# A change to a kernel

A Trainium2 kernel in raw Bass. Each change is traced through the code before it is run; then its result is given, and at the end why.

## The inputs

The reference program's inputs, by name, type and shape:

~~~text
L0_attn_x: float32 [1, 2048, 256]
L0_attn_w_qkv: float32 [768, 256]
L0_attn_w_out: float32 [256, 256]
L0_ffn_rg_w: float32 [16, 256]
L0_ffn_ru_w: float32 [16, 256]
L0_ffn_extra_scale: float32 [16]
L0_ffn_extra_bias: float32 [16]
L0_ffn_Wg: float32 [16, 176, 256]
L0_ffn_Wu: float32 [16, 176, 256]
L0_ffn_Wd: float32 [16, 256, 176]
L0_ffn_Sg: float32 [352, 256]
L0_ffn_Su: float32 [352, 256]
L0_ffn_Sd: float32 [256, 352]
L0_c: float32 [1, 256]
L0_wmod: float32 [256, 1536]
~~~

## The kernel

This version passes the check below. Parts that the changes do not touch are left out, as marked.

~~~python
from contextlib import ExitStack
import concourse.bass as bass
from concourse import mybir
P = 128
S_LEN, D = 2048, 256
HEADS, DH = 16, 16
CH = 64
KD = D // P
TILES = S_LEN // P
GROUPS = TILES // 2
NE, TOPK, FI = 16, 4, 176
FH = FI // 2
# ... lines 13 to 18 left out
MASKS = 2 * (CH - 1)
WIN = 3 * CH
CAP = S_LEN + P
# ... lines 22 to 28 stand in the diff
L1_OPS, L2_OPS = 16, 15
R_OPS, P_OPS = 24, 5
LD = 13 * 16
F32 = mybir.dt.float32
F32R = mybir.dt.float32r
U32 = mybir.dt.uint32
# ... lines 35 to 38 left out
def plain(eng):
    eng.nop(nofuse=True)
def for_tiles(eng, body):
    for t in range(4):
        body(t, t, t // 2, 0)
    with eng.Fori(1, TILES // 4 - 1) as i:
        for t in range(4):
            body(4 * i + t, t, 2 * i + t // 2, i)
    last = TILES // 4 - 1
    for t in range(4):
# ... lines 49 to 60 stand in the diff
    def __init__(self, eng, sem, base):
        self.eng, self.sem, self.base, self.k = eng, sem, base, 0
    def mark(self, ins):
        ins.then_inc(self.sem, 1)
        self.k += 1
        return self
    def wait(self, is_plain=False):
        self.eng.wait_ge(self.sem, self.base + self.k)
        if is_plain:
            plain(self.eng)
# ... lines 71 to 75 left out
def inverse_std(eng, ch, mv, nw, rs, nm):
    v, y, a, b = [nw[:, i, :] for i in range(4)]
    ch.mark(eng.tensor_scalar(v, mv[:, :, 1], EPS, None, ALU.add)).wait()
    ch.mark(eng.tensor_scalar(y.bitcast(I32), v.bitcast(I32), -0.5, float(0x5F3759DF), ALU.mult, ALU.add)).wait()
    for i in range(3):
        ch.mark(eng.scalar_tensor_tensor(out=a, in0=y, scalar=-0.5, in1=y, op0=ALU.mult, op1=ALU.mult)).wait()
        ch.mark(eng.tensor_tensor(b, a, v, ALU.mult)).wait()
        to = rs[:, :] if i == 2 else y
        ch.mark(eng.scalar_tensor_tensor(out=to, in0=b, scalar=1.5, in1=y, op0=ALU.add, op1=ALU.mult)).wait()
    ch.mark(eng.scalar_tensor_tensor(out=nm[:, :], in0=mv[:, :, 0], scalar=-1.0, in1=rs[:, :], op0=ALU.mult, op1=ALU.mult))
# ... lines 86 to 96 left out
def project_qkv(nc, A, T, ctx, own):
    def sb(name, shape, dt=F32):
        return ctx.enter_context(nc.sbuf_tensor(name, shape, dt))
    def pb(name, shape):
        return ctx.enter_context(nc.psum_tensor(name, shape, F32))
    def sem(name):
        return own.enter_context(nc.semaphore(name))
    def sems(name, n):
        return [sem(f"{name}{i}") for i in range(n)]
# ... lines 106 to 136 left out
    c_ld, wm_ld, w_ld, k_ld, e_ld = sem("c_ld"), sems("wm_ld", 2), sem("w_ld"), sem("k_ld"), sem("e_ld")
    c_exp, c_dve, c_col_done = sem("c_exp"), sem("c_dve"), sem("c_col_done")
    mod_mm, mod_cp, gate_dve = sem("mod_mm"), sem("mod_cp"), sem("gate_dve")
    w_hi, w_lo, wo_dve, wo_hi, wo_lo, cst = [sem(x) for x in ("w_hi", "w_lo", "wo_dve", "wo_hi", "wo_lo", "cst")]
    pre_pool, kv_st, z_set, z_st = sem("pre_pool"), sem("kv_st"), sem("z_set"), sem("z_st")
    xin_ld = sems("xin_ld", 2)
    ln1_dve, ln1_act, ln1_mod, h1_ready = [sem(x) for x in ("ln1_dve", "ln1_act", "ln1_mod", "h1_ready")]
    th1_mm, hT_hi, hT_lo, carry = sem("th1_mm"), sem("hT_hi"), sem("hT_lo"), sem("carry")
    qk_mm, qk_hi, qk_lo, qk_st, qk0_ld = [sem(x) for x in ("qk_mm", "qk_hi", "qk_lo", "qk_st", "qk0_ld")]
    v_mm, v_ev = sem("v_mm"), sem("v_ev")
# ... lines 147 to 159 stand in the diff
        def load_in(tiles, par):
            for j, n in enumerate(tiles):
                for c in range(2):
                    src = x_t[n, c] if not isinstance(n, int) or n >= 0 else (A["x"][0:CH, :], x_t[TILES - 1, 0])[c]
                    eng.dma_start(x_in[c * CH:(c + 1) * CH, par, j, :], src).then_inc(xin_ld[par], 16)
        load_in((-1, -1), 1)
        eng.dma_start(wmod[:, :, 0:2 * D], A["wmod"][:, :, 0:2 * D]).then_inc(wm_ld[0], 16)
        load_in((0, 1), 0)
        eng.dma_start(ident[:, :], A["ident"]).then_inc(k_ld, 16)
        eng.dma_start(tri_raw[:, :, :], A["tris"]).then_inc(k_ld, 16)
        eng.dma_start(mk_raw[:, :, :], A["masks"]).then_inc(k_ld, 16)
# ... lines 171 to 184 stand in the diff
                          q_ev[:, :, :, :].rearrange("p l m (j x) -> p (l m j) x", j=2).bitcast(F32)).then_inc(qk_st, 16)
            eng.dma_start(k_scr[g].rearrange("l m p x -> p l m x"), k_ev[:, :, :, :].bitcast(F32)).then_inc(qk_st, 16)
        for_groups(eng, group)
        eng.wait_ge(kv_st, 16 * GROUPS)
        eng.wait_ge(qk_st, 32 * GROUPS)
# ... lines 190 to 194 left out
    def _(eng):
# ... lines 196 to 204 left out
        def normalise_x(g, par):
            eng.wait_ge(ln1_dve, L1_OPS * (g + 2))
            if runs(g, 0):
                eng.wait_ge(ln1_mod, g + 1)
            for j in range(2):
                eng.activation(xn[:, j, :], x_in[:, par, j, :], ACT.Identity, bias=ln_nm[:, j:j + 1],
                               scale=ln_rs[:, j:j + 1]).then_inc(ln1_act, 1)
        def h_hi(g, par, tiles):
            eng.wait_ge(th1_mm, g + 2)
            if runs(g, 1):
                eng.wait_ge(carry, g)
# ... lines 216 to 218 left out
            for j in tiles:
                eng.activation(hT[:, par, :, 0, :, CH * (1 + j):CH * (2 + j)], v[:, j], ACT.Copy).then_inc(hT_hi, 1)
        normalise_x(-1, 1)
        normalise_x(0, 0)
# ... lines 223 to 226 left out
        normalise_x(1, 1)
        def group(g, u, i):
            for j, ev in enumerate((q_ev, q_ev, k_ev, k_ev)):
                if j == 0 and runs(g, 1):
# ... lines 231 to 240 stand in the diff
                eng.activation(VW[:, bass.ds(2 * g + j, 1), :, 0:2 * DH].rearrange("p o h (w d) -> p (o w) h d", w=2),
                               VB[j][:, :].rearrange("p (w h d) -> p w h d", w=2, h=HEADS), ACT.Copy).then_inc(v_ev, 1)
            if isinstance(g, int) and g == 1:
                eng.wait_ge(wo_dve, KD)
                eng.activation(wo_hl[:, :, 0, :], w_raw[:, :, 3 * D:4 * D], ACT.Copy).then_inc(wo_hi, 1)
        for_groups(eng, group)
    @block.gpsimd
    def _(eng):
        eng.memset(kval[:, :, :].bitcast(F32), 0.0).then_inc(pre_pool, 1)
        eng.wait_ge(pre_pool, 1)
        eng.memset(kval[:, 0, 0:CH].bitcast(F32), -BIG).then_inc(pre_pool, 1)
        eng.wait_ge(pre_pool, 2)
        def modulate(g):
            eng.wait_ge(ln1_act, 2 * g + 4)
            if runs(g, 0):
                eng.wait_ge(h1_ready, g + 1)
            eng.tensor_tensor(h_t[:, :, :], xn[:, :, :], mod[:, 1:2, :].broadcast_to([P, 2, D]), ALU.mult).then_inc(ln1_mod, 1)
# ... lines 258 to 261 left out
        def carry_on(g, par):
            eng.wait_ge(hT_lo, 2 * g + 1)
            if runs(g, 2):
                eng.wait_ge(v_mm, 2 * g - 2)
# ... lines 266 to 272 stand in the diff
        carry_on(0, 0)
        modulate(1)
        def group(g, u, i):
            if runs(g, 0, GROUPS - 2):
                carry_on(g + 1, 1 - u)
            if runs(g, 0, GROUPS - 3):
# ... lines 279 to 283 left out
        for i in range(2):
            eng.memset(Q2[i][VALID:VALID + 1, :, :, :, 0:CH].bitcast(F32), 1.0).then_inc(pre_pool, 1)
# ... lines 286 to 290 left out
    def _(eng):
# ... lines 292 to 298 left out
        ch.mark(eng.tensor_tensor(c_tmp[:, 3, :], c_in[:, :], c_tmp[:, 2, :], ALU.mult)).wait()
        for k in range(KD):
            eng.tensor_scalar(c_col[:, k, :], ones_f[:, :], c_tmp[:, 3, k:k + 1], None, ALU.mult).then_inc(c_col_done, 1)
        def stats(g, par, count):
            ch = Chain(eng, ln1_dve, L1_OPS * (g + 1))
            eng.wait_ge(xin_ld[par], 64 * count)
            if runs(g, 0):
                eng.wait_ge(ln1_act, 2 * g + 2)
                ch.wait()
            plain(eng)
            for j in range(2):
                ch.mark(eng.bn_stats(ln_st[:, j, :], x_in[:, par, j, :]))
            ch.wait(True)
            for j in range(2):
                ch.mark(eng.bn_aggr(ln_mv[:, j, :], ln_st[:, j, :]))
            ch.wait()
            inverse_std(eng, ch, ln_mv, ln_nw, ln_rs, ln_nm)
            assert ch.k == L1_OPS
# ... lines 317 to 325 left out
        eng.tensor_scalar(mod[:, 0, :], QB[0][:, 0:D], 1.0, None, ALU.mult).then_inc(mod_cp, 1)
# ... lines 327 to 333 left out
        eng.tensor_scalar(mod[:, 2, :], VB[0][:, D:2 * D], 1.0, None, ALU.mult).then_inc(mod_cp, 1)
        eng.tensor_scalar(mod[:, 3, :], VB[1][:, 0:D], 1.0, None, ALU.add).then_inc(mod_cp, 1)
        for i, raw in enumerate((VB[0][:, 0:D], VB[1][:, D:2 * D])):
# ... lines 337 to 339 left out
            ch.mark(eng.tensor_scalar(g_tmp[:, 2, :], raw, -1.0, 0.25, ALU.mult, ALU.max))
            ch.mark(eng.tensor_scalar(g_tmp[:, 1, :], raw, 0.0, 2.0, ALU.is_ge, ALU.mult)).wait()
            ch.mark(eng.tensor_tensor(g_tmp[:, 0, :], raw, g_tmp[:, 2, :], ALU.max)).wait()
            eng.scalar_tensor_tensor(out=(gate_a[:, :], T["gb"][:, :])[i], in0=g_tmp[:, 1, :], scalar=-1.0,
                                     in1=g_tmp[:, 0, :], op0=ALU.add, op1=ALU.mult).then_inc(gate_dve, 2)
        def constants_and_out_weights():
            eng.wait_ge(gate_dve, 5)
            for k in range(KD):
                eng.tensor_tensor(w_raw[:, k, 3 * D:4 * D], w_raw[:, k, 3 * D:4 * D], gate_a[:, :], ALU.mult).then_inc(wo_dve, 1)
# ... lines 349 to 356 left out
            eng.wait_ge(e_ld, 64)
            eng.tensor_copy(r_hl[:, :, 0, :], r_raw[:, :, :]).then_inc(cst, 1)
# ... lines 359 to 376 stand in the diff
        def modulation(b, bank):
            for k in range(KD):
# ... lines 379 to 401 left out
        def group(g, u, i):
            eng.wait_ge(hT_lo, 2 * g + 3)
            eng.wait_ge(carry, g + 1)
# ... lines 405 to 430 left out
def attention_and_routing(nc, A, T, ctx, own):
    def sb(name, shape, dt=F32):
        return ctx.enter_context(nc.sbuf_tensor(name, shape, dt))
    def pb(name, shape):
        return ctx.enter_context(nc.psum_tensor(name, shape, F32))
    def sem(name):
        return own.enter_context(nc.semaphore(name))
    def sems(name, n):
        return [sem(f"{name}{i}") for i in range(n)]
# ... lines 440 to 474 left out
    first, xres_ld, qk_ld = sem("first"), sems("xres_ld", 4), sem("qk_ld")
# ... lines 476 to 480 left out
    th2_mm, h2T_hi, h2T_lo = sem("th2_mm"), sem("h2T_hi"), sem("h2T_lo")
    x1_st, h2_st, disp = sems("x1_st", 4), sems("h2_st", 4), sems("disp", 4)
    r_mm, r_act, r_dve, rank_mm, p_dve = [sem(x) for x in ("r_mm", "r_act", "r_dve", "rank_mm", "p_dve")]
# ... lines 484 to 486 left out
    LAST = TILES - 1
    @block.sync
    def _(eng):
# ... lines 490 to 531 left out
        for t in range(4):
            eng.wait_ge(x1_st[t], 16 * (TILES // 4) + 16)
            eng.wait_ge(h2_st[t], 16 * (TILES // 4) + 16)
            eng.wait_ge(disp[t], 16 * TOPK * (TILES // 4) + 16)
    @block.scalar
    def _(eng):
        def max_out(n, e, p2):
            eng.wait_ge(mt_mm, n + 1)
            if runs(n, 2):
                eng.wait_ge(mm_ld[p2], 16 * e)
            eng.activation(mT[:, p2, :], Y[0:HEADS, 0:P], ACT.Copy).then_inc(mt_cp, 1)
        def o_hi(m):
            eng.wait_ge(to_mm, m + 1)
            eng.activation(oT[:, 0, :, :], Y[:, 0:D].rearrange("p (k x) -> p k x", k=KD), ACT.Copy).then_inc(oT_hi, 1)
# ... lines 546 to 551 left out
        def h2_hi(m, tm):
            eng.wait_ge(th2_mm, m + 1)
            eng.activation(h2T[:, tm, 0, :, :], X[:, 0:D].rearrange("p (k x) -> p k x", k=KD), ACT.Copy).then_inc(h2T_hi, 1)
        def router_exp(g, part):
            if part == 0:
                eng.wait_ge(r_mm, g + 1)
                v = X[:, 0:4 * NE].rearrange("p (a u x) -> p a u x", a=2, u=2)
                if runs(g, 1):
                    eng.wait_ge(r_dve, R_OPS * g)
                eng.activation(rt[:, 0, :, :], v[:, :, 0, :], ACT.Exp, scale=-1.0).then_inc(r_act, 1)
            else:
                eng.wait_ge(r_dve, R_OPS * g + 7)
                eng.activation(rt[:, 6, :, :], rt[:, 5, :, :], ACT.Exp).then_inc(r_act, 1)
# ... lines 565 to 589 stand in the diff
        router_exp(GROUPS - 1, 1)
    @block.gpsimd
    def _(eng):
# ... lines 593 to 596 left out
        def modulate(m, tm, im):
# ... lines 598 to 600 left out
            eng.tensor_tensor(h2t[:, :], xn2[:, :], mod[:, 3, :], ALU.mult).then_inc(ln2_mod, 1)
            eng.wait_ge(ln2_mod, m + 1)
            if runs(m, 4):
                eng.wait_ge(th2_mm, m - 2)
                eng.wait_ge(h2_st[tm], 16 * im + 16)
                eng.wait_ge(disp[tm], 16 * TOPK * im + 16)
            eng.tensor_tensor(h2[:, tm, :], h2t[:, :], mod[:, 2, :], ALU.add).then_inc(h2_ready, 1)
        def dispatch(g, t, par):
            eng.wait_ge(p_dve, P_OPS * g + 4)
            plain(eng)
            for k in range(TOPK):
                eng.indirect_dma_start(T["xs_scr"], bass.IndirectOffsetOnAxis(ap=slot_u[:, par, t % 2, k:k + 1], axis=0),
# ... lines 613 to 626 left out
    def _(eng):
# ... lines 628 to 657 left out
        def stats(m, tm):
            ch = Chain(eng, ln2_dve, L2_OPS * m + 1)
            if runs(m, 1):
                eng.wait_ge(ln2_act, m)
            ch.wait(True)
            ch.mark(eng.bn_stats(ln_st[:, :], x1[:, tm, :])).wait(True)
            ch.mark(eng.bn_aggr(ln_mv[:, 0, :], ln_st[:, :])).wait()
            inverse_std(eng, ch, ln_mv, ln_nw, ln_rs, ln_nm)
            assert ch.k == L2_OPS - 1
        def h2_lo(m, tm):
            eng.wait_ge(h2T_hi, m + 1)
            eng.tensor_tensor(h2T[:, tm, 1, :, :], X[:, 0:D].rearrange("p (k x) -> p k x", k=KD),
                              f(h2T[:, tm, 0, :, :]), ALU.subtract).then_inc(h2T_lo, 1)
        def b3(ap):
            return ap.unsqueeze(2).broadcast_to([P, 2, NE])
        def route_scores(g):
            c = Chain(eng, r_dve, R_OPS * g)
            v = X[:, 0:4 * NE].rearrange("p (a u x) -> p a u x", a=2, u=2)
            eng.wait_ge(r_act, 2 * g + 1)
            c.mark(eng.tensor_scalar(rt[:, 1, :, :], rt[:, 0, :, :], 1.0, None, ALU.add)).wait()
            c.mark(eng.reciprocal(rt[:, 2, :, :], rt[:, 1, :, :])).wait()
            c.mark(eng.tensor_tensor(rt[:, 3, :, :], v[:, :, 0, :], rt[:, 2, :, :], ALU.mult)).wait()
            c.mark(eng.tensor_tensor(rt[:, 4, :, :], v[:, :, 1, :], rt[:, 3, :, :], ALU.mult)).wait()
            c.mark(eng.scalar_tensor_tensor(out=rt[:, 9, :, :], in0=rt[:, 4, :, :], scalar=-1.0, in1=rt[:, 4, :, :],
                                            op0=ALU.mult, op1=ALU.max)).wait()
            c.mark(eng.tensor_reduce(r_sm[:, 0, :], rt[:, 9, :, :], AX.X, ALU.max, negate=True)).wait()
            c.mark(eng.tensor_tensor(rt[:, 5, :, :], rt[:, 9, :, :], b3(r_sm[:, 0, :]), ALU.add))
            assert c.k == 7
        def route(g, par):
# ... lines 687 to 704 left out
            c.mark(eng.tensor_tensor(ohw[:, :, :, :], onehot[:, par], rt[:, 4, :, :].unsqueeze(2).broadcast_to([P, 2, TOPK, NE]),
                                     ALU.mult)).wait()
# ... lines 707 to 713 left out
            assert c.k == R_OPS - 7
        def place(g, n, par, prev):
            c = Chain(eng, p_dve, P_OPS * g)
            eng.wait_ge(rank_mm, g + 1)
            v = X[:, 0:2 * NE].rearrange("p (a x) -> p a x", a=2)
            c.mark(eng.tensor_tensor(rank_f[:, :, :], v, iota_e[:, 1:2, :].broadcast_to([P, 2, NE]), ALU.add)).wait()
            c.mark(eng.tensor_tensor(ohs[:, :, :, :], onehot[:, par], rank_f[:, :, :].unsqueeze(2).broadcast_to([P, 2, TOPK, NE]),
                                     ALU.mult)).wait()
            c.mark(eng.tensor_reduce(pk[:, par, :, TOPK:2 * TOPK], ohs[:, :, :, :], AX.X, ALU.add)).wait()
            if prev is not None:
                for t, count in prev:
                    eng.wait_ge(disp[t], count + 16)
            c.mark(eng.tensor_copy(slot_u[:, par, :, :], pk[:, par, :, TOPK:2 * TOPK]))
            c.mark(eng.tensor_scalar(pack[:, bass.ds(n, 2), :], pk[:, par], 1.0, None, ALU.mult)).wait()
            assert c.k == P_OPS
        eng.memset(msum[:, 0, 0, :].bitcast(F32), 0.0).then_inc(first, 1)
        for q in range(4):
            row_max(0, 0, q)
        def tile(n, t, e, i):
            m, tm, im, p2 = n - 1, (t - 1) % 4, i if t else i - 1, (t + 1) % 2
            if runs(n, 1):
                normalise(m)
            if runs(n, 0, TILES - 2):
# ... lines 737 to 766 stand in the diff
        route(GROUPS - 1, 1)
        place(GROUPS - 1, TILES - 2, 1, [(2, 64 * im), (3, 64 * im)])
        eng.wait_ge(cnt_mm, 1)
        eng.tensor_copy(T["count"][:, :], X[:, 0:NE]).then_inc(cnt_cp, 1)
    @block.tensor
    def _(eng):
        def keys(par, head, j):
            return K2[par][:, head, CH * j:CH * (j + 2)]
# ... lines 775 to 795 left out
        def weigh(n, q):
            eng.wait_ge(exp_done, 4 * n + q + 1)
            for hh in range(4):
                head = 4 * q + hh
                mm = eng.matmul(O[:, head // 8, (head % 8) * VC:(head % 8 + 1) * VC], prob[:, q, hh * P:(hh + 1) * P],
                                VW[:, bass.ds(n, 1), head, :].rearrange("p o x -> p (o x)"), start=True, stop=True)
            mm.then_inc(pv_mm, 1)
# ... lines 803 to 814 left out
        def transpose_h2(m, tm):
            eng.wait_ge(h2_ready, m + 1)
            for k in range(KD):
                mm = eng.transpose(X[:, k * P:(k + 1) * P], h2[:, tm, k * P:(k + 1) * P], ident[:, :])
            mm.then_inc(th2_mm, 1)
        def router(g, t0):
            eng.wait_ge(h2T_lo, 2 * g + 2)
# ... lines 822 to 826 left out
        def ranks(g, par):
            eng.wait_ge(r_dve, R_OPS * g + R_OPS)
            for a in range(2):
                eng.matmul(X[:, a * NE:(a + 1) * NE], tri[:, 0, :], mask_e[:, par, a, :], start=True, stop=False)
                mm = eng.matmul(X[:, a * NE:(a + 1) * NE], tri[:, 1, :], msum[:, par, a, :], start=False, stop=True)
            mm.then_inc(rank_mm, 1)
# ... lines 833 to 835 left out
        scores(1, 1, 0, 0)
        def tile(n, t, e, i):
# ... lines 838 to 849 stand in the diff
                scores(n1, j1, par1, 1)
            if runs(n, 1):
# ... lines 852 to 857 stand in the diff
            weigh(n, 0)
            if runs(n, 1):
# ... lines 860 to 863 left out
            weigh(n, 1)
            if more:
# ... lines 866 to 889 stand in the diff
        transpose_h2(LAST, 3)
        router(GROUPS - 1, 2)
        eng.wait_ge(r_dve, R_OPS * (GROUPS - 1) + 5)
        ranks(GROUPS - 1, 1)
        eng.wait_ge(p_dve, P_OPS * (GROUPS - 1) + 1)
        eng.matmul(X[:, 0:NE], tri[:, 1, :], msum[:, 0, 0, :], start=True, stop=True).then_inc(cnt_mm, 1)
def experts_and_output(nc, A, T, out, ctx, own):
    def sb(name, shape, dt=F32):
        return ctx.enter_context(nc.sbuf_tensor(name, shape, dt))
    def pb(name, shape):
        return ctx.enter_context(nc.psum_tensor(name, shape, F32))
    def sem(name):
        return own.enter_context(nc.semaphore(name))
    def sems(name, n):
        return [sem(f"{name}{i}") for i in range(n)]
    ident, iota_e, pack, count, gb = T["ident"], T["iota_e"], T["pack"], T["count"], T["gb"]
    xs, ys = T["xs_scr"], T["ys_scr"]
    NS = STEPS_RUN
    gu_raw = sb("gu_raw", [P, NE, KD, 2 * FI])
    dn_raw = sb("dn_raw", [FH, NE, 2, D])
    gu_hl = sb("gu_hl", [P, RING, KD, 2, 2 * FI], F32R)
    dn_hl = sb("dn_hl", [FH, RING, 2, 2, D], F32R)
# ... lines 912 to 922 left out
    g_oh = sb("g_oh", [P, TILES, TOPK, NE])
    g_sh = sb("g_sh", [P, TILES, TOPK])
    g_row = sb("g_row", [P, TILES, TOPK])
    g_idx = sb("g_idx", [P, TILES, TOPK], U32)
# ... lines 927 to 929 left out
    h_act = sb("h_act", [P, 2, SH_I])
    aT = sb("aT", [FH, 2, 2, 4, P], F32R)
# ... lines 932 to 941 stand in the diff
    YP = [pb(f"YP{i}", [P, 512]) for i in range(2)]
    cst_ld, sh_ld, wq_ld = sem("cst_ld"), sem("sh_ld"), sems("wq_ld", 4)
    tb, col_mm, step_tab, g_tab = sem("tb"), sem("col_mm"), sem("step_tab"), sem("g_tab")
    pad_st, sh_split = sem("pad_st"), sem("sh_split")
    first_hi, first_lo, w_split = sem("first_hi"), sem("first_lo"), sem("w_split")
    xs_ld = sems("xs_ld", 4)
    xt_mm, xT_hi2, xT_lo2 = sem("xt_mm"), sem("xT_hi2"), sem("xT_lo2")
    gu_mm, silu, gated = sem("gu_mm"), sem("silu"), sem("gated")
# ... lines 950 to 956 stand in the diff
    @block.sync
    def _(eng):
# ... lines 959 to 962 left out
        with eng.Fori(0, NE // 4) as i:
            for e in range(4):
                row = eng.value_load(pad_i[0:1, 0, bass.ds(4 * i + e, 1)], min_val=0, max_val=NE * CAP)
                eng.dma_start(xs[bass.ds(row, P), :], T["zeros"][:, :]).then_inc(pad_st, 16)
        eng.wait_ge(step_tab, 1)
        eng.wait_ge(pad_st, 16 * NE)
        def load_x(w, t):
            if runs(w, 4):
                eng.wait_ge(xt_mm, w - 3)
            row = eng.value_load(step_i[0:1, 0, bass.ds(w, 1)], min_val=0, max_val=NE * CAP)
            eng.dma_start(x_st[:, t, :], xs[bass.ds(row, P), :]).then_inc(xs_ld[t], 16)
        def store_y(w, t):
            eng.wait_ge(y_out, w + 1)
            plain(eng)
# ... lines 977 to 983 stand in the diff
                load_x(w + 4, t)
            else:
                load_h2(w + 4 - NS, t)
        def load_h2(n, t):
            eng.wait_ge(xt_mm, NS + n - 3)
            plain(eng)
            eng.dma_start(x_st[:, t, :], T["h2_scr"][n]).then_inc(xs_ld[t], 16)
        for_steps(eng, step, NS)
        store_y(NS - 2, 2)
        store_y(NS - 1, 3)
        def load_x1(n, t):
            if runs(n, 2):
                eng.wait_ge(fin_dve, FIN * (n - 2) + 1)
                plain(eng)
            eng.dma_start(x1_in[:, t % 2, :], T["x1_scr"][n]).then_inc(x1_ld[t % 2], 16)
        def store_out(n, t):
            eng.wait_ge(fin_dve, FIN * (n + 1))
            plain(eng)
            for c in range(2):
                eng.dma_start(out.rearrange("(c n q) d -> n c q d", c=2, n=TILES)[n, c],
                              o_st[c * CH:(c + 1) * CH, t % 2, :]).then_inc(o_out[t % 2], 16)
# ... lines 1005 to 1014 left out
        for t in range(2):
            eng.wait_ge(o_out[t], 32 * (TILES // 2))
# ... lines 1017 to 1020 left out
    def _(eng):
# ... lines 1022 to 1028 left out
        def a_hi(w, p2, k, counts=1):
# ... lines 1030 to 1035 left out
        for r in range(RING):
            eng.wait_ge(wq_ld[0], 32)
            eng.activation(gu_hl[:, r, :, 0, :], gu_raw[:, r], ACT.Copy).then_inc(first_hi, 1)
# ... lines 1039 to 1045 stand in the diff
                eng.wait_ge(gated, w - 1)
            eng.activation(g_act[:, p2, 0:FI], GU[p2][:, 0:FI], ACT.Silu).then_inc(silu, 1)
            x_hi(w + 2, p2)
            if runs(w, 1):
                if runs(w, 3):
                    eng.wait_ge(y_mm, w - 2)
                a_hi(w - 1, 1 - p2, 2)
            if isinstance(w, int) and w < 3:
                raw_weights(w + 1)
            if isinstance(w, int) and w == 3:
                eng.dma_start(sgu_raw[:, :, :, :], A["sgu"]).then_inc(sh_ld, 16)
                eng.dma_start(sdn_raw[:, :, :], A["sd"]).then_inc(sh_ld, 16)
        for_steps(eng, step, NS)
# ... lines 1059 to 1071 left out
    def _(eng):
        def split_lo(e, r, raw_g, raw_d):
# ... lines 1074 to 1081 stand in the diff
            split_lo(e, r, raw_g, raw_d)
        eng.nop(nofuse=True).then_inc(w_split, 1)
        eng.wait_ge(tb, TB_PAD)
        for q in range(1, NE // RING):
            eng.wait_ge(wq_ld[q], 32)
        with eng.Fori(1, NE // RING) as i:
            for r in range(RING):
                e = RING * i + r
                last = eng.value_load(pad_i[0:1, 1, bass.ds(e - RING, 1)], min_val=0, max_val=NS)
                eng.wait_ge(y_mm, last)
                plain(eng)
                expert(e, r, gu_raw[:, bass.ds(e, 1)].rearrange("p e k x -> p (e k) x"),
                       dn_raw[:, bass.ds(e, 1)].rearrange("p e k x -> p (e k) x"))
# ... lines 1095 to 1097 left out
        c2.mark(eng.tensor_tensor(sdn_raw[:, :, :], sdn_raw[:, :, :], gb[0:FH, :].unsqueeze(1).broadcast_to([FH, 4, D]),
                                  ALU.mult)).wait()
# ... lines 1100 to 1102 left out
        c2.mark(eng.tensor_tensor(sdn_hl[:, :, 1, :], sdn_raw[:, :, :], sdn_hl[:, :, 0, :].bitcast(F32), ALU.subtract))
        assert c2.k == SH_OPS
        eng.wait_ge(g_tab, 1)
# ... lines 1106 to 1120 stand in the diff
        c = Chain(eng, tb, 0)
        def row(i):
            return tab[:, i, :]
        n_t, cum, before, shift, pads = row(0), row(1), row(2), row(3), row(4)
# ... lines 1125 to 1129 left out
        c.mark(eng.tensor_tensor(tab2[:, 0], over(count[:, :], True), over(j128, False), ALU.is_gt)).wait()
# ... lines 1131 to 1133 left out
        c.mark(eng.tensor_tensor(tab2[:, 0], tab2[:, 1], over(n_t, False), ALU.mult)).wait()
        c.mark(eng.tensor_reduce(cum, tab2[:, 0], AX.X, ALU.add)).wait()
        c.mark(eng.tensor_tensor(before, cum, n_t, ALU.subtract))
        c.mark(eng.tensor_tensor(pads, e_cap, count[:, :], ALU.add)).wait()
# ... lines 1138 to 1140 left out
        c.mark(eng.scalar_tensor_tensor(out=shift, in0=before, scalar=-float(P), in1=e_cap, op0=ALU.mult, op1=ALU.add))
        c.mark(eng.tensor_scalar(row(5), cum, part, None, ALU.is_le)).wait()
        c.mark(eng.tensor_reduce(col[:, 0:1], row(5), AX.X, ALU.add))
        c.mark(eng.tensor_tensor(row(6), row(5), ringw, ALU.mult)).wait()
        c.mark(eng.tensor_reduce(col[:, 2:3], row(6), AX.X, ALU.add))
        c.mark(eng.tensor_scalar(row(7), e_row, col[:, 0:1], None, ALU.is_equal)).wait()
        c.mark(eng.tensor_tensor(row(6), row(7), shift, ALU.mult)).wait()
        c.mark(eng.tensor_reduce(col[:, 4:5], row(6), AX.X, ALU.add)).wait()
        c.mark(eng.scalar_tensor_tensor(out=col[:, 5:6], in0=part, scalar=float(P), in1=col[:, 4:5], op0=ALU.mult, op1=ALU.add))
        c.mark(eng.tensor_scalar(col[:, 6:7], col[:, 0:1], float(NE), float(NE * CAP), ALU.is_ge, ALU.mult)).wait()
# ... lines 1151 to 1153 left out
        c.mark(eng.tensor_scalar(col[:, 1:2], col[:, 3:4], float(NE - RING), 4.0, ALU.min, ALU.mult)).wait()
# ... lines 1155 to 1158 left out
        for r in range(RING):
            eng.wait_ge(first_hi, 2 * r + 2)
            eng.tensor_tensor(gu_hl[:, r, :, 1, :], gu_raw[:, r], gu_hl[:, r, :, 0, :].bitcast(F32), ALU.subtract).then_inc(first_lo, 1)
            eng.tensor_tensor(dn_hl[:, r, :, 1, :], dn_raw[:, r], dn_hl[:, r, :, 0, :].bitcast(F32), ALU.subtract).then_inc(first_lo, 1)
        def gather_rows():
            c.mark(eng.tensor_tensor(g_oh[:, :, :, :], pack[:, :, 0:TOPK].unsqueeze(3).broadcast_to([P, TILES, TOPK, NE]),
                                     e_row.unsqueeze(1).unsqueeze(1).broadcast_to([P, TILES, TOPK, NE]), ALU.is_equal)).wait()
            c.mark(eng.tensor_tensor(g_oh[:, :, :, :], g_oh[:, :, :, :],
                                     shift.unsqueeze(1).unsqueeze(1).broadcast_to([P, TILES, TOPK, NE]), ALU.mult)).wait()
            c.mark(eng.tensor_reduce(g_sh[:, :, :], g_oh[:, :, :, :], AX.X, ALU.add)).wait()
            c.mark(eng.tensor_tensor(g_row[:, :, :], pack[:, :, TOPK:2 * TOPK], g_sh[:, :, :], ALU.subtract)).wait()
            eng.tensor_copy(g_idx[:, :, :], g_row[:, :, :]).then_inc(g_tab, 1)
# ... lines 1171 to 1178 left out
        def y_gate(w, t, i):
            eng.wait_ge(y_mm, w + 1)
            if runs(w, 4):
                eng.wait_ge(ys_st[t], 16 * i + 16)
            eng.tensor_tensor(y_st[:, t, :], YP[t % 2][:, 0:D], gb[:, :], ALU.mult).then_inc(y_out, 1)
# ... lines 1184 to 1190 stand in the diff
                eng.wait_ge(ht_mm, w - 1)
            eng.tensor_tensor(h_act[:, p2, 0:FI], GU[p2][:, FI:2 * FI], g_act[:, p2, 0:FI], ALU.mult).then_inc(gated, 1)
            x_lo(w + 2, p2)
            if runs(w, 2):
                y_gate(w - 2, (t - 2) % 4, i if t >= 2 else i - 1)
# ... lines 1196 to 1214 stand in the diff
            assert c.k == FIN
# ... lines 1216 to 1225 stand in the diff
            eng.wait_ge(ht_mm, w - 1)
            eng.tensor_tensor(h_act[:, p2, :], GU[1][:, 0:SH_I], g_act[:, p2, :], ALU.mult).then_inc(gated, 1)
            if runs(n, 0, TILES - 3):
                x_lo(w + 2, p2)
            if isinstance(n, int) and n < 2:
# ... lines 1231 to 1241 stand in the diff
        for a in range(2):
            mm = eng.matmul(YP[0][0:1, a * P:(a + 1) * P], pair[:, a:a + 1], ident[:, :], start=True, stop=True)
        mm.then_inc(col_mm, 1)
        eng.wait_ge(step_tab, 1)
        def transpose_x(w, t, count):
            eng.wait_ge(xs_ld[t], 16 * count)
# ... lines 1248 to 1254 left out
        def gate_up(w, t, entry):
            (need, slot), p2 = entry, t % 2
            eng.wait_ge(w_split, need + 1)
            eng.wait_ge(xT_lo2, w + 1)
            if runs(w, 2):
                eng.wait_ge(gated, w - 1)
            three(eng, GU[p2][:, 0:2 * FI],
                  [x_pairs(p2, k) + tuple(gu_hl[:, bass.ds(slot, 1), k, hl, :].rearrange("p o x -> p (o x)") for hl in range(2))
                   for k in range(KD)]).then_inc(gu_mm, 1)
# ... lines 1264 to 1271 left out
        def down(w, t, entry):
            slot, p2 = entry[1], t % 2
# ... lines 1274 to 1276 left out
            three(eng, YP[p2][:, 0:D],
                  [(aT[:, p2, 0, k, :], aT[:, p2, 1, k, :]) +
                   tuple(dn_hl[:, bass.ds(slot, 1), k, hl, :].rearrange("p o x -> p (o x)") for hl in range(2))
                   for k in range(2)]).then_inc(y_mm, 1)
        def load_entry(w):
            v = eng.value_load(step_i[0:1, 1, bass.ds(w, 1)], min_val=0, max_val=4 * (NE - RING) + RING - 1)
            return v // 4 * 4, v % 4
        transpose_x(0, 0, 1)
# ... lines 1285 to 1297 stand in the diff
            if runs(w, 1):
                transpose_a(w - 1, (t - 1) % 4, 2)
        for_steps(eng, step, NS)
        eng.wait_ge(sh_split, SH_OPS)
        def shared_down(n, t):
            w, p2 = NS + n, t % 2
            eng.wait_ge(aT_lo, w + 1)
            if runs(n, 2):
                eng.wait_ge(fin_dve, FIN * (n - 2) + 1)
# ... lines 1307 to 1328 left out
def program(nc, A, out):
    with ExitStack() as keep:
        T = {}
        for name, shape in (("q_scr", (GROUPS, 2, 2, 2, P, P)), ("k_scr", (GROUPS, 2, 2, P, 2 * WIN)),
                            ("kv_scr", (GROUPS, HEADS, WIN)), ("x1_scr", (TILES, P, D)), ("h2_scr", (TILES, P, D)),
                            ("xs_scr", (NE * CAP + P, D)), ("ys_scr", (STEPS_RUN * P, D))):
            T[name] = nc.dram_tensor(name, shape, F32).ap()
        for name, shape in (("ident", [P, P]), ("iota_e", [P, 2, NE]), ("gb", [P, D]), ("pack", [P, TILES, 3 * TOPK]),
                            ("count", [P, NE]), ("zeros", [P, D])):
            T[name] = keep.enter_context(nc.sbuf_tensor(name, shape, F32))
        with ExitStack() as shared:
            for name, shape, dt in (("mod", [P, 4, D], F32), ("VW", [P, TILES, HEADS, VC], F32), ("esc", [P, 2, NE], F32),
# ... lines 1341 to 1343 left out
                T[name] = shared.enter_context(nc.sbuf_tensor(name, shape, dt))
            for name, shape in (("Q2", [VALID + 1, 2, 2, HEADS // 2, P]), ("K2", [VALID + 1, HEADS, WIN]),
                                ("MM", [MASKS + 1, HEADS * P])):
                T[name] = [shared.enter_context(nc.sbuf_tensor(f"{name}_{i}", shape, F32R)) for i in range(2)]
# ... lines 1348 to 1399 left out
~~~

## The check

Each version is built for the chip and then run in the instruction-level simulator with its race detector on. The run must end, and the outputs must be finite and agree with the reference within bounds. A version can fail by a data race, a semaphore race, a deadlock, NaN or inf, wrong values, a read of memory that it has not written, or a refusal by the build. The simulator fills memory that was never written with NaN and refuses most reads of bytes that still belong to an earlier tile.

## Change 1, to the kernel above

~~~diff
--- before.py
+++ after.py
@@ -22,7 +22,7 @@
 STEPS = (S_LEN * TOPK + NE * (P - 1)) // P
 ONE_V = 2 * DH
 VC = ONE_V + 1
-STEPS_RUN = -(-STEPS // 4) * 4
+STEPS_RUN = -(-STEPS // 8) * 8
 RING = 4
 TB_PAD, TB_COL = 10, 25
 SH_OPS, FIN = 5, 1 + TOPK
@@ -49,12 +49,12 @@
         body(4 * last + t, t, 2 * last + t // 2, last)
 def for_steps(eng, body, count):
     for t in range(4):
-        body(t, t, 0)
-    with eng.Fori(1, count // 4 - 1) as i:
-        for t in range(4):
-            body(4 * i + t, t, i)
+        body(t, t, 0, t == 0, t == 3)
+    with eng.Fori(0, (count - 8) // 8) as j:
+        for u in range(8):
+            body(8 * j + 4 + u, u % 4, 2 * j + 1 + u // 4, u == 0, u == 7)
     for t in range(4):
-        body(count - 4 + t, t, count // 4 - 1)
+        body(count - 4 + t, t, count // 4 - 1, t == 0, t == 3)
 def runs(n, low, high=None):
     return not isinstance(n, int) or (n >= low and (high is None or n <= high))
 class Chain:
@@ -147,13 +147,12 @@
     block = ctx.enter_context(nc.Block())
     x_t = A["x"].rearrange("(c n q) d -> n c q d", c=2, n=TILES)
     def for_groups(eng, body):
-        for u in range(2):
-            body(u, u, 0)
-        with eng.Fori(1, GROUPS // 2 - 1) as i:
-            for u in range(2):
-                body(2 * i + u, u, i)
-        for u in range(2):
-            body(GROUPS - 2 + u, u, GROUPS // 2 - 1)
+        body(0, 0, 0)
+        with eng.Fori(0, GROUPS // 2 - 2) as i:
+            body(2 * i + 1, 1, i)
+            body(2 * i + 2, 0, i + 1)
+        for g in range(GROUPS - 3, GROUPS):
+            body(g, g % 2, g // 2)
     @block.sync
     def _(eng):
         eng.dma_start(c_in[:, :], A["c"]).then_inc(c_ld, 16)
@@ -171,14 +170,16 @@
         eng.dma_start(iota_e[:, :, :], A["iotas"]).then_inc(k_ld, 16)
         eng.wait_ge(ln1_act, 2)
         load_in((2, 3), 1)
+        eng.wait_ge(ln1_act, 4)
+        load_in((4, 5), 0)
         eng.wait_ge(pre_pool, 2)
         for g in range(GROUPS):
             eng.dma_start(T["kv_scr"][g], kval[:, 0 if g == 0 else 1, :].bitcast(F32)).then_inc(kv_st, 16)
         def group(g, u, i):
-            if runs(g, 0, GROUPS - 3):
-                eng.wait_ge(ln1_act, 2 * g + 4)
+            if runs(g, 0, GROUPS - 4):
+                eng.wait_ge(ln1_act, 2 * g + 6)
                 plain(eng)
-                load_in((2 * g + 4, 2 * g + 5), u)
+                load_in((2 * g + 6, 2 * g + 7), 1 - u)
             eng.wait_ge(qk_lo, 4 * g + 4)
             plain(eng)
             eng.dma_start(q_scr[g].rearrange("l m j p x -> p (l m j) x"),
@@ -231,10 +232,10 @@
                     eng.wait_ge(qk_st, 32 * g)
                 eng.wait_ge(qk_mm, 4 * g + j + 1)
                 eng.activation(ev[:, 0, j % 2, :], QB[j][:, 0:ev.shape[3]], ACT.Copy).then_inc(qk_hi, 1)
+            if runs(g, 0, GROUPS - 3):
+                normalise_x(g + 2, u)
             if runs(g, 0, GROUPS - 2):
                 h_hi(g + 1, 1 - u, (0, 1))
-            if runs(g, 0, GROUPS - 3):
-                normalise_x(g + 2, u)
             for j in range(2):
                 eng.wait_ge(v_mm, 2 * g + j + 1)
                 plain(eng)
@@ -266,7 +267,8 @@
             plain(eng)
             a = hT[:, par].rearrange("p k l c x -> p (k l c) x")
             b = hT[:, 1 - par].rearrange("p k l c x -> p (k l c) x")
-            eng.tensor_copy(a[:, :, 0:CH], b[:, :, 2 * CH:3 * CH]).then_inc(carry, 1)
+            last = b[:, :, 2 * CH:3 * CH]
+            eng.tensor_scalar(a[:, :, 0:CH], last.bitcast(F32), 1.0, None, ALU.mult).then_inc(carry, 1)
         eng.wait_ge(mod_cp, 2)
         modulate(-1)
         modulate(0)
@@ -359,18 +361,19 @@
             eng.wait_ge(cst, 7)
             eng.tensor_tensor(r_hl[:, :, 1, :], r_raw[:, :, :], f(r_hl[:, :, 0, :]), ALU.subtract).then_inc(cst, 1)
         def group(g, u, i):
-            if runs(g, 0, GROUPS - 3):
-                stats(g + 2, u, i + 2 + u)
             for j, ev in enumerate((q_ev, q_ev, k_ev, k_ev)):
                 eng.wait_ge(qk_hi, 4 * g + j + 1)
                 eng.tensor_tensor(ev[:, 1, j % 2, :], QB[j][:, 0:ev.shape[3]], f(ev[:, 0, j % 2, :]), ALU.subtract).then_inc(qk_lo, 1)
             if runs(g, 0, GROUPS - 2):
                 h_lo(g + 1, 1 - u, (0, 1))
+            if runs(g, 0, GROUPS - 4):
+                stats(g + 3, 1 - u, i + 3)
             if isinstance(g, int) and g == 0:
                 constants_and_out_weights()
             if isinstance(g, int) and g == GROUPS - 1:
                 eng.wait_ge(wo_hi, 1)
                 eng.tensor_tensor(wo_hl[:, :, 1, :], w_raw[:, :, 3 * D:4 * D], f(wo_hl[:, :, 0, :]), ALU.subtract).then_inc(wo_lo, 1)
+        stats(2, 0, 2)
         for_groups(eng, group)
     @block.tensor
     def _(eng):
@@ -565,25 +568,27 @@
         max_out(0, 0, 0)
         def tile(n, t, e, i):
             for q in range(4):
-                if q == 1 and runs(n, 2):
-                    h2_hi(n - 2, (t - 2) % 4)
                 eng.wait_ge(st_mm, 4 * n + q + 1)
                 if runs(n, 1):
                     eng.wait_ge(pv_mm, 4 * n + q - 3)
                 eng.activation(prob[:, q, :], TB[q % 2][:, :], ACT.Exp, scale=SCALE).then_inc(exp_done, 1)
                 if q == 0 and runs(n, 1):
                     o_hi(n - 1)
-            if runs(n, 0, TILES - 2):
-                max_out(n + 1, e + t % 2, (t + 1) % 2)
-            if t % 2 == 1 and runs(n, 3):
-                router_exp(e - 1, 0)
+                if q == 0 and t % 2 == 0 and runs(n, 4):
+                    router_exp(e - 2, 0)
+                if q == 2 and runs(n, 0, TILES - 2):
+                    max_out(n + 1, e + t % 2, (t + 1) % 2)
+                if q == 2 and t % 2 == 0 and runs(n, 4):
+                    router_exp(e - 2, 1)
+            if runs(n, 2):
+                h2_hi(n - 2, (t - 2) % 4)
             if runs(n, 1):
                 normalise_x1(n - 1, (t - 1) % 4)
-            if t % 2 == 1 and runs(n, 3):
-                router_exp(e - 1, 1)
         for_tiles(eng, tile)
+        router_exp(GROUPS - 2, 0)
+        o_hi(LAST)
+        router_exp(GROUPS - 2, 1)
         h2_hi(LAST - 1, 2)
-        o_hi(LAST)
         normalise_x1(LAST, 3)
         h2_hi(LAST, 3)
         router_exp(GROUPS - 1, 0)
@@ -737,30 +742,32 @@
                 row_max(n + 1, p2, 0)
             if runs(n, 1):
                 o_lo(m)
-            if runs(n, 2):
-                h2_lo(n - 2, (t - 2) % 4)
+            if t % 2 == 0 and runs(n, 4):
+                route_scores(e - 2)
             if runs(n, 0, TILES - 2):
                 row_max(n + 1, p2, 1)
                 row_max(n + 1, p2, 2)
+            if t % 2 == 1 and runs(n, 5):
+                place(e - 2, n - 5, (t // 2) % 2, [(t - 1, 64 * (i - 1)), (t, 64 * (i - 1))] if runs(n, 9) else None)
             if runs(n, 1):
                 residual(m, tm, im)
             if runs(n, 0, TILES - 2):
                 row_max(n + 1, p2, 3)
-            if t % 2 == 1 and runs(n, 3):
-                route_scores(e - 1)
+            if runs(n, 2):
+                h2_lo(n - 2, (t - 2) % 4)
             if runs(n, 1):
                 stats(m, tm)
-            if t % 2 == 1 and runs(n, 3):
-                route(e - 1, (t // 2 + 1) % 2)
             if t % 2 == 0 and runs(n, 4):
-                place(e - 2, n - 4, (t // 2) % 2, [(t, 64 * (i - 1)), (t + 1, 64 * (i - 1))] if runs(n, 8) else None)
+                route(e - 2, (t // 2) % 2)
         for_tiles(eng, tile)
         im = TILES // 4 - 1
         normalise(LAST)
-        h2_lo(LAST - 1, 2)
+        route_scores(GROUPS - 2)
         o_lo(LAST)
         residual(LAST, 3, im)
+        h2_lo(LAST - 1, 2)
         stats(LAST, 3)
+        route(GROUPS - 2, 0)
         place(GROUPS - 2, TILES - 4, 0, [(0, 64 * im), (1, 64 * im)])
         h2_lo(LAST, 3)
         route_scores(GROUPS - 1)
@@ -838,12 +845,6 @@
             j, par, p2, m = t % 2, (t // 2) % 2, t % 2, n - 1
             n1, j1, par1 = n + 1, (t + 1) % 2, ((t + 1) // 2) % 2
             more = runs(n, 0, TILES - 2)
-            if runs(n, 2):
-                if t % 2 == 0 and runs(n, 4):
-                    eng.wait_ge(r_dve, R_OPS * (e - 2) + 5)
-                if t % 2 == 1 and runs(n, 5):
-                    eng.wait_ge(p_dve, P_OPS * (e - 2) + 1)
-                transpose_h2(n - 2, (t - 2) % 4)
             eng.wait_ge(mm_ld[p2], 16 * e + 16)
             scores_t(n, j, par, p2, 0)
             if more:
@@ -852,6 +853,9 @@
                 if more:
                     eng.wait_ge(mt_cp, n + 1)
                 transpose_o(m)
+            if t % 2 == 1 and runs(n, 5):
+                eng.wait_ge(h2T_lo, n - 2)
+                ranks(e - 2, par)
             scores_t(n, j, par, p2, 1)
             if more:
                 scores(n1, j1, par1, 2)
@@ -866,24 +870,27 @@
                 if runs(n, 1):
                     eng.wait_ge(ln2_dve, L2_OPS * m + 1)
                 transpose_max(n1, (t + 1) % 2)
+            if runs(n, 2):
+                if t % 2 == 0 and runs(n, 4):
+                    eng.wait_ge(r_dve, R_OPS * (e - 2) + 5)
+                if t % 2 == 1 and runs(n, 5):
+                    eng.wait_ge(p_dve, P_OPS * (e - 2) + 1)
+                transpose_h2(n - 2, (t - 2) % 4)
             scores_t(n, j, par, p2, 3)
             weigh(n, 2)
+            weigh(n, 3)
             if t % 2 == 1 and runs(n, 3):
                 router(e - 1, (t - 3) % 4)
-            if t % 2 == 0 and runs(n, 4):
-                eng.wait_ge(h2T_lo, n - 1)
-                ranks(e - 2, par)
-            weigh(n, 3)
             if runs(n, 0, TILES - 3):
                 if t % 2 == 0:
                     eng.wait_ge(qk_ld, LD * (e + 1))
                 scores(n + 2, t % 2, ((t + 2) // 2) % 2, 0)
         for_tiles(eng, tile)
-        eng.wait_ge(r_dve, R_OPS * (GROUPS - 2) + 5)
-        transpose_h2(LAST - 1, 2)
         eng.wait_ge(ln2_dve, L2_OPS * (LAST - 1) + 1)
         transpose_o(LAST)
         project_out(LAST)
+        eng.wait_ge(r_dve, R_OPS * (GROUPS - 2) + 5)
+        transpose_h2(LAST - 1, 2)
         eng.wait_ge(h2T_lo, LAST)
         ranks(GROUPS - 2, 0)
         eng.wait_ge(p_dve, P_OPS * (GROUPS - 2) + 1)
@@ -932,10 +939,10 @@
     y_st = sb("y_st", [P, 4, D])
     x1_in = sb("x1_in", [P, 2, D])
     z_in = sb("z_in", [P, 2, D])
-    y_in = sb("y_in", [P, 2, TOPK, D])
+    y_in = sb("y_in", [P, 4, TOPK, D])
     o_st = sb("o_st", [P, 2, D])
     w_now = sb("w_now", [P, 2, TOPK])
-    idx_now = sb("idx_now", [P, 2, TOPK], U32)
+    idx_now = sb("idx_now", [P, 4, TOPK], U32)
     XT = [pb(f"XT{i}", [P, 512]) for i in range(2)]
     GU = [pb(f"GU{i}", [P, 512]) for i in range(2)]
     HT = [pb(f"HT{i}", [P, 512]) for i in range(2)]
@@ -950,7 +957,7 @@
     ht_mm, aT_hi, aT_lo = sem("ht_mm"), sem("aT_hi"), sem("aT_lo")
     y_mm, y_out = sem("y_mm"), sem("y_out")
     ys_st = sems("ys_st", 4)
-    x1_ld, y_gt, fin_dve, o_out = sems("x1_ld", 2), sems("y_gt", 2), sem("fin_dve"), sems("o_out", 2)
+    x1_ld, y_gt, fin_dve, o_out = sems("x1_ld", 2), sems("y_gt", 4), sem("fin_dve"), sems("o_out", 2)
     w_cp, idx_cp = sem("w_cp"), sem("idx_cp")
     block = ctx.enter_context(nc.Block())
     ITEMS = NS + TILES
@@ -977,7 +984,7 @@
             eng.dma_start(ys[bass.ds(P * w, P), :], y_st[:, t, :]).then_inc(ys_st[t], 16)
         for t in range(4):
             load_x(t, t)
-        def step(w, t, i):
+        def step(w, t, i, first, last):
             if runs(w, 2):
                 store_y(w - 2, (t - 2) % 4)
             if runs(w, 0, NS - 5):
@@ -1039,7 +1046,7 @@
             eng.activation(dn_hl[:, r, :, 0, :], dn_raw[:, r], ACT.Copy).then_inc(first_hi, 1)
         x_hi(0, 0)
         x_hi(1, 1)
-        def step(w, t, i):
+        def step(w, t, i, first, last):
             p2 = t % 2
             eng.wait_ge(gu_mm, w + 1)
             if runs(w, 2):
@@ -1074,8 +1081,8 @@
             eng.tensor_tensor(gu_hl[:, r, :, 1, :], raw_g, gu_hl[:, r, :, 0, :].bitcast(F32), ALU.subtract).then_inc(w_split, 1)
             eng.tensor_tensor(dn_hl[:, r, :, 1, :], raw_d, dn_hl[:, r, :, 0, :].bitcast(F32), ALU.subtract).then_inc(w_split, 1)
         def expert(e, r, raw_g, raw_d):
-            eng.tensor_copy(gu_hl[:, r, :, 0, :], raw_g).then_inc(w_split, 1)
-            eng.tensor_copy(dn_hl[:, r, :, 0, :], raw_d).then_inc(w_split, 1)
+            eng.tensor_scalar(gu_hl[:, r, :, 0, :], raw_g, 1.0, None, ALU.mult).then_inc(w_split, 1)
+            eng.tensor_scalar(dn_hl[:, r, :, 0, :], raw_d, 1.0, None, ALU.mult).then_inc(w_split, 1)
             eng.wait_ge(w_split, 4 * (e - RING) + 3)
             if not isinstance(e, int):
                 plain(eng)
@@ -1106,15 +1113,15 @@
         for t in range(4):
             eng.wait_ge(ys_st[t], 16 * (NS // 4) + 16)
         def tile(n, t, e, i):
-            if runs(n, 2):
-                eng.wait_ge(fin_dve, FIN * (n - 1))
-                plain(eng)
-            eng.tensor_copy(idx_now[:, t % 2, :], g_idx[:, bass.ds(n, 1), :].rearrange("p o k -> p (o k)")).then_inc(idx_cp, 1)
+            if runs(n, 4):
+                eng.wait_ge(fin_dve, FIN * (n - 3))
+            plain(eng)
+            eng.tensor_copy(idx_now[:, t, :], g_idx[:, bass.ds(n, 1), :].rearrange("p o k -> p (o k)")).then_inc(idx_cp, 1)
             eng.wait_ge(idx_cp, n + 1)
             plain(eng)
             for k in range(TOPK):
-                eng.indirect_dma_start(y_in[:, t % 2, k, :], None, ys,
-                                       bass.IndirectOffsetOnAxis(ap=idx_now[:, t % 2, k:k + 1], axis=0)).then_inc(y_gt[t % 2], 16)
+                eng.indirect_dma_start(y_in[:, t, k, :], None, ys,
+                                       bass.IndirectOffsetOnAxis(ap=idx_now[:, t, k:k + 1], axis=0)).then_inc(y_gt[t], 16)
         for_tiles(eng, tile)
     @block.vector
     def _(eng):
@@ -1184,7 +1191,7 @@
         x_lo(0, 0)
         x_lo(1, 1)
         gather_rows()
-        def step(w, t, i):
+        def step(w, t, i, first, last):
             p2 = t % 2
             eng.wait_ge(silu, w + 1)
             if runs(w, 2):
@@ -1196,19 +1203,19 @@
             if runs(w, 1):
                 a_lo(w - 1, 1 - p2, 2)
         for_steps(eng, step, NS)
-        def finish(n, t, i2):
+        def finish(n, t, i2, i4):
             p2 = t % 2
             c = Chain(eng, fin_dve, FIN * n)
             eng.wait_ge(y_mm, NS + n + 1)
             eng.wait_ge(x1_ld[p2], 16 * i2 + 16)
             c.mark(eng.tensor_tensor(z_in[:, p2, :], YP[p2][:, 0:D], x1_in[:, p2, :], ALU.add)).wait()
-            eng.wait_ge(y_gt[p2], 16 * TOPK * (i2 + 1))
+            eng.wait_ge(y_gt[t], 16 * TOPK * (i4 + 1))
             acc = z_in[:, p2, :]
             for k in range(TOPK):
                 if k == TOPK - 1 and runs(n, 2):
                     eng.wait_ge(o_out[p2], 32 * i2)
                 to = o_st[:, p2, :] if k == TOPK - 1 else z_in[:, p2, :]
-                c.mark(eng.scalar_tensor_tensor(out=to, in0=y_in[:, p2, k, :], scalar=w_now[:, p2, k:k + 1],
+                c.mark(eng.scalar_tensor_tensor(out=to, in0=y_in[:, t, k, :], scalar=w_now[:, p2, k:k + 1],
                                                 in1=acc, op0=ALU.mult, op1=ALU.add))
                 if k < TOPK - 1:
                     c.wait()
@@ -1216,10 +1223,10 @@
         def weights(n, p2):
             eng.tensor_scalar(w_now[:, p2, :], pack[:, bass.ds(n, 1), 2 * TOPK:3 * TOPK].rearrange("p o k -> p (o k)"), 1.0,
                               None, ALU.mult).then_inc(w_cp, 1)
-        def finish_tile(m, t, i2):
+        def finish_tile(m, t, i2, i4):
             weights(m, t % 2)
             eng.wait_ge(w_cp, m + 1)
-            finish(m, t, i2)
+            finish(m, t, i2, i4)
         def tile(n, t, e, i):
             w, p2 = NS + n, t % 2
             eng.wait_ge(silu, w + 1)
@@ -1231,11 +1238,11 @@
                 y_gate(w - 2, (t - 2) % 4, NS // 4 - 1)
             a_lo(w - 1, 1 - p2, 4 if runs(n, 1) else 2)
             if runs(n, 2):
-                finish_tile(n - 2, (t - 2) % 4, e - 1)
+                finish_tile(n - 2, (t - 2) % 4, e - 1, i if t >= 2 else i - 1)
         for_tiles(eng, tile)
         a_lo(NS + TILES - 1, 1, 4)
         for n in (TILES - 2, TILES - 1):
-            finish_tile(n, n % 4, GROUPS - 1)
+            finish_tile(n, n % 4, GROUPS - 1, TILES // 4 - 1)
     @block.tensor
     def _(eng):
         eng.wait_ge(tb, TB_COL)
@@ -1285,13 +1292,15 @@
         transpose_x(1, 1, 1)
         eng.wait_ge(first_lo, 2 * RING)
         entry = {}
-        def step(w, t, i):
-            if t == 0:
+        def step(w, t, i, first, last):
+            if first:
+                entry.clear()
                 entry[0] = load_entry(w)
-            gate_up(w, t, entry[t])
-            before = entry[t - 2] if t >= 2 else load_entry(w - 2) if runs(w, 2) else None
-            if t < 3:
-                entry[t + 1] = load_entry(w + 1)
+            k = len(entry) - 1
+            gate_up(w, t, entry[k])
+            before = entry[k - 2] if k >= 2 else load_entry(w - 2) if runs(w, 2) else None
+            if not last:
+                entry[k + 1] = load_entry(w + 1)
             transpose_x(w + 2, (t + 2) % 4, (i + 1) + (1 if t >= 2 else 0))
             if runs(w, 2):
                 down(w - 2, (t - 2) % 4, before)
~~~

### Trace

1. Hunks in order.
 - `STEPS_RUN` is rounded to 8; `for_steps` is unrolled by 8 and passes `first` and `last`.
 - `for_groups` peels group 0, loops over pairs from group 1, and peels the last three groups.
 - Sync: an added `load_in((4, 5), 0)`; the in-loop load moves one group further ahead (`x_in`, `ln1_act`).
 - Scalar: `normalise_x` goes before `h_hi`.
 - Gpsimd: the carry copy becomes a `tensor_scalar` multiply.
 - Vector: `stats` runs three groups ahead, plus `stats(2, 0, 2)`.
 - Attention: `router_exp`, `max_out`, `h2_hi`, `route_scores`, `place`, `h2_lo`, `route`, `transpose_h2` and `ranks` move (bank X; `r_mm`, `r_act`, `r_dve`, `rank_mm`, `p_dve`).
 - Experts: `y_in`, `idx_now` and `y_gt` get four slots; `expert` uses `tensor_scalar`; `finish` takes `i4`; the tensor `entry` is indexed by trip position.

2. Steps count. `STEPS` = (8192 + 2032) // 128 = 79. Rounding to 4 and to 8 both give 80, so `ys_scr` keeps its size. Prologue w = 0..3; `Fori(0, 9)` gives 8j+4+u: 4..11 on the first trip, 36..43 at j = 4, 68..75 at j = 8; epilogue 76..79. i = 2j+1+u//4 is 1 at w = 4, 2 at w = 8 and 18 at w = 75. All agree with w // 4.

3. Entries. In the loop `first` clears the dictionary; k = len − 1 runs 0..7. At u = 0, k = 0 and `before` is reloaded with `load_entry(w - 2)`; at u = 2, `entry[0]` belongs to w−2. In the prologue at w = 2, k = 2 and before = `entry[0]`. No register value crosses the back edge. Closed, apart from register pressure.

4. Group order. GROUPS = 16 // 2 = 8. `body(0, 0, 0)`; `Fori(0, 2)`: i = 0 gives groups 1 and 2, i = 1 gives groups 3 and 4; then Python integers 5, 6, 7. Every group is visited once, with u = g % 2 and i = g // 2. Numerically this is complete. The old form had the integers 0, 1, 6 and 7, with 2..5 in the loop. So group 1 is no longer a Python integer. Which bodies test for a particular integer?

5. The tests on integers in the bodies. Vector has `isinstance(g, int) and g == 0` for `constants_and_out_weights()`: group 0 is still peeled. Vector has `g == GROUPS - 1`: 7 is still an integer. Scalar has `if isinstance(g, int) and g == 1:` around `eng.wait_ge(wo_dve, KD)` and `eng.activation(wo_hl[:, :, 0, :], w_raw[:, :, 3 * D:4 * D], ACT.Copy).then_inc(wo_hi, 1)`. Scalar now calls the body with 0, an expression for 1 and 3, an expression for 2 and 4, then 5, 6, 7. `isinstance` is false for the expressions, and no integer among 0, 5, 6, 7 equals 1. The activation is therefore never emitted.

6. Who waits? Vector's group 7 has `eng.wait_ge(wo_hi, 1)` before the subtraction into `wo_hl[:, :, 1, :]`. The only printed increment of `wo_hi` is the activation of step 5. With it gone the value stays 0 and vector stops there. The low half and `wo_lo` never follow. The subtraction that would read the unwritten high half comes after the stuck wait on the same queue, so that read is not reached on vector.

7. Could something before group 7 fail first? The `x_in` rotation: `load_in((4, 5), 0)` waits `ln1_act >= 4`, met by `normalise_x(-1)` and `normalise_x(0)`, the last readers of parity 0; `bn_stats` of that slot precedes the normalisation through `ln1_dve`. In the loop, group g loads group g+3 after `2 * g + 6`: that is the normalisation of group g+1, the same parity. For g = 0 it is 6, slot 1; for g = 4 it is 14, slot 1, loading tiles 14 and 15. Closed.

8. `stats` counts: `stats(2, 0, 2)` waits 128 on `xin_ld[0]`, loads (0,1) and (4,5). g = 0: `stats(3, 1, 3)`, third load into slot 1. g = 1, i = 0: `stats(4, 0, 3)`. g = 4, i = 2: `stats(7, 1, 5)`, fifth load into slot 1. The guard stops it at g = 4, and the loop's last group is 4, so no group beyond 7 is touched. Its wait `ln1_act >= 2 * g + 2` is 6 for stats(2), given by `normalise_x(1)`, issued on scalar before the loop. Closed.

9. Is there an earlier cycle from the swapped `normalise_x`? In scalar group 0, `normalise_x(2)` waits `ln1_mod >= 3`, from `modulate(1)`, which gpsimd issues before its loop. In group 1, `normalise_x(3)` needs `modulate(2)`, after `carry_on(1)`, which waits `hT_lo >= 3`, from `h_lo(1)` in vector's group 0 after `h_hi(1)` in scalar's group 0. No cycle. The carry's new `tensor_scalar` reads and writes SBUF on gpsimd, with 1.0 as factor; the values are the same.

10. Attention briefly. At odd n = 5, `router(1)` fills X; at n = 6 (e = 3) `router_exp(1, 0)` and `route_scores(1)` read it, and `transpose_h2(4)` waits `r_dve` at R_OPS + 5, after the X reads. At n = 7 `ranks(1)` waits `r_dve` for the full group and `h2T_lo >= 5`; `place(1, 2)` reads X, and `transpose_h2(5)` waits its first `p_dve`. The order holds. The gather: slot t is rewritten after `fin_dve` reaches FIN(n−3), that is finish(n−4); `y_gt[t]` is expected at 64(i4+1). Closed. Each of these lies behind step 6 in the program.

11. Weighing. The moved loads and statistics are ordered, and the attention reorder shows no fault. The peeling of group 1 into a `Fori` drops the single producer of `wo_hi`, on every schedule, and vector's wait in group 7 then has no increment to meet it. The forecast is a run that stops in the projection phase with vector stuck on `wo_hi >= 1`, whether the build or the simulator reports it.

Verdict before the run: it deadlocks (chance of passing: 3 in 100).

### Result

The version deadlocked.

~~~text
DeadlockException: Deadlock detected!
simulate(): machine quiescent with 6 timeline(s) still parked — deadlock:
  The program has branches, so an instruction said to be still to come may never run.
  Core 0: DVE is stuck at I-1065 (TensorTensor, kernel.py:375): wo_hi (Sem115) is 0 and must be >= 1. Nothing found on this core adds to it.
  Core 0: ACT is stuck at I-1507 (EventSemaphore, just before kernel.py:545): barrier_Pool_Activation_PE_DVE_SP_release (Sem97) is 0 and must be >= 1. PL I-1516 (EventSemaphore, just before kernel.py:600) would add 4, but comes 1 instruction after I-1515, where PL is stuck; 2 more instructions would add to it.
  Core 0: SP is stuck at I-1513 (EventSemaphore): barrier_Pool_Activation_PE_DVE_SP_release (Sem97) is 0 and must be >= 1. PL I-1516 (EventSemaphore, just before kernel.py:600) would add 4, but comes 1 instruction after I-1515, where PL is stuck; 2 more instructions would add to it.
  Core 0: PE is stuck at I-1509 (EventSemaphore, just before kernel.py:788): barrier_Pool_Activation_PE_DVE_SP_release (Sem97) is 0 and must be >= 1. PL I-1516 (EventSemaphore, just before kernel.py:600) would add 4, but comes 1 instruction after I-1515, where PL is stuck; 2 more instructions would add to it.
  Core 0: PL is stuck at I-1515 (EventSemaphore, just before kernel.py:600): barrier_Pool_Activation_PE_DVE_SP_gather (Sem96) is 3 and must be >= 4. DVE I-1510 (Drain, just before kernel.py:734) would add 1, but comes 2 instructions after I-1065, where DVE is stuck; 8 more instructions would add to it.
~~~

## Trying a fix

Steps 5 and 6 found this fault. The message matches them: DVE is stuck at kernel.py:375, `wo_hi` is 0 and must be >= 1, and nothing adds to it. ACT, SP, PE and PL stand at a barrier behind it. The producer needs a group that is still a Python integer; group 0 is the nearest.

~~~diff
--- before.py
+++ after.py
@@ -242,5 +242,5 @@
                 eng.activation(VW[:, bass.ds(2 * g + j, 1), :, 0:2 * DH].rearrange("p o h (w d) -> p (o w) h d", w=2),
                                VB[j][:, :].rearrange("p (w h d) -> p w h d", w=2, h=HEADS), ACT.Copy).then_inc(v_ev, 1)
-            if isinstance(g, int) and g == 1:
+            if isinstance(g, int) and g == 0:
                 eng.wait_ge(wo_dve, KD)
                 eng.activation(wo_hl[:, :, 0, :], w_raw[:, :, 3 * D:4 * D], ACT.Copy).then_inc(wo_hi, 1)
~~~

The activation is now emitted once, at the end of scalar's group 0. Its wait for `wo_dve` is met in vector's group 0, whose `h_lo(1)` and `stats(3, 1, 3)` need from scalar only work that it issues before that point, so no cycle arises. No count or buffer changes. The remaining risk is a fault in the reordered attention or the experts, parts of which are left out and which the deadlock kept from running. Chance of passing: 77 in 100.

The patched version passed the check.

The run confirms that one emitted producer of `wo_hi` is enough, and that the reordered attention and the four-slot gather pass behind it; the patched version was not run on a chip. The patch cures the fault and keeps all of the change. Scalar now waits for `wo_dve` at the end of group 0, before group 1's work. `g == GROUPS - 3`, which is 5, would be another integer group ahead of vector's group 7.

## Why change 1 failed

The rule comes from the code and the message: a wait needs an increment that is really emitted, and a guard `isinstance(g, int) and g == ...` emits its body only for a group that `for_groups` passes as a Python integer. Before the change `for_groups` peeled groups 0, 1, 6 and 7, so the guard held exactly once. A chip would hang too; the Trainium skill lists unsatisfiable semaphore waits among the causes of hangs.

The trace in hindsight. The forecast was right. Step 5 decided it and holds; step 6 placed the stop in vector's group 7, as the run did. Steps 2 and 4 hold when recounted: `STEPS_RUN` is 80 under either rounding, and `GROUPS` is 8 with two trips of the loop. Two details are false, though neither changes a conclusion. In step 7 only `normalise_x(0, 0)` reads parity 0; `normalise_x(-1, 1)` reads parity 1. In step 9 the `hT_lo >= 3` of `carry_on(1)` does not come from `h_lo(1)`: the tensor engine's group 0 waits for the same count, and vector's group 0 needs that group's products through `qk_hi` before it issues `h_lo(1)`. The count is therefore reached before `h_lo(1)`, in vector lines that are left out. The failing run shows that nothing earlier in the projection phase stops it. It never reached the reordered attention or the four-slot gather; the patched version contains both unchanged and passed, which settles them for the simulator only. Step 1 lists the `tensor_scalar` in `expert` and no later step judges it; the patched version keeps it and passed, with the same limit. Step 3 left register pressure open; the patched version builds with the same `entry` code.

To carry over. When a change alters which iterations of a loop are peeled into Python integers, list the new integers and test every `isinstance(g, int) and g == ...` in every engine's body against them, above all where the guarded instruction holds the only increment of a semaphore.
